# A change to a kernel

A Trainium2 kernel in raw Bass. Each change is traced through the code before it is run; then its result is given, and at the end why.

## The inputs

From the reference program:

~~~python
kernel_name = 'mk_vit_tower_d1_tok_img768_r4_924ded'
~~~

The reference program's inputs, by name, type and shape:

~~~text
x: float32 [8, 3, 128, 128]
L0_tok_gamma: float32 [3840]
L0_tok_beta: float32 [3840]
L0_tok_W: float32 [3840, 192]
L0_tok_b: float32 [192]
L0_attn_W_in: float32 [902, 192]
L0_attn_conv_w: float32 [512, 1, 4]
L0_attn_conv_b: float32 [512]
L0_attn_dt_bias: float32 [6]
L0_attn_A_log: float32 [6]
L0_attn_D_param: float32 [6]
L0_attn_norm_w: float32 [384]
L0_attn_W_out: float32 [192, 384]
L0_ffn_Ws: float32 [192, 9]
L0_ffn_bs: float32 [9]
L0_ffn_W1: float32 [9, 192, 768]
L0_ffn_b1: float32 [9, 768]
L0_ffn_W2: float32 [9, 768, 192]
L0_ffn_b2: float32 [9, 192]
~~~

## The kernel

This version passes the check below. Parts that the changes do not touch are left out, as marked.

~~~python
import concourse.bass as bass
from concourse import mybir
from contextlib import ExitStack
FP32 = mybir.dt.float32
I32 = mybir.dt.int32
U32 = mybir.dt.uint32
ALU = mybir.AluOpType
ACT = mybir.ActivationFunctionType
AX = mybir.AxisListType
P = 128
TOKENS, D = 512, 192
TILES = TOKENS // P
IMGS, SEQ = 8, 64
PATCH, CH = 16, 3
SHIFTS = 5
# ... lines 16 to 21 stand in the diff
TAPS = 4
XB = (0, 1, 2, 0)
YB = (3, 1, 2, 0)
NE, FF = 9, 768
NR = NE - 1
FC = FF // P
FH = FF // 2
KB = D - P
OVER = (TOKENS - 1) // P
SLOTS = NR + OVER
STEPS = TILES + NR
EPS = 1e-5
MAGIC = 0x5F3759DF
C_ID, C_STRICT, C_CUM = 0, P, 2 * P
C_MULT = 3 * P
C_IOTA = C_MULT + KT
# ... lines 38 to 41 left out
V_GAMMA, V_BETA = 0, SHIFTS * KT
V_TOKB = 2 * SHIFTS * KT
V_CW = V_TOKB + D
V_CB = V_CW + NC4 * TAPS
V_DTB = V_CB + NC4
# ... lines 47 to 49 left out
V_BS = V_NW + DI // P
V_N = V_BS + NE
def vit_tower(nc, xT_d, wtok_d, const_d, vec_d, win_d, wout_d, ws_d, b2_d, w1a_d, w1b_d, w2_d, rows_d, base_d, out_d):
    ctx = ExitStack()
    with ctx:
        def sb(name, shape, dt=FP32):
            return ctx.enter_context(nc.sbuf_tensor(name, shape, dt))
        def sem(name):
            return ctx.enter_context(nc.semaphore(name))
        cst = sb("cst", [P, C_N])
        vec = sb("vec", [P, V_N])
        win = sb("win", [DH, 2, 2 * DI + 2 * DS + NH])
        wout = sb("wout", [P, DI // P, D])
        ws = sb("ws", [P, 2, NE])
        b2 = sb("b2", [NE, D])
        w1 = sb("w1", [P, NE, 2, FF])
# ... lines 66 to 72 stand in the diff
            for d in dims:
                n *= d
            a = arena[:, place[0]:place[0] + n]
            place[0] += n
            if len(dims) == 2:
                a = a.rearrange("p (a b) -> p a b", b=dims[1])
            if len(dims) == 3:
                a = a.rearrange("p (a b c) -> p a b c", b=dims[1], c=dims[2])
            return a
# ... lines 82 to 88 stand in the diff
        yzT = acc[:, 0:3].rearrange("p a b -> p (a b)").rearrange("p (t c) -> p t c", c=DI)
        Ct = view(TOKENS)
        zs = view(TILES, DI)
        segr = view(2, NH, P)
        E = view(2, NH, P)
        x_tm = view(TILES, DI)
        xdt = view(TILES, DI)
        xD = view(TILES, DI)
# ... lines 97 to 105 stand in the diff
        u = sb("u", [P, TILES, D])
        uT = sb("uT", [P, 2, TOKENS])
        mv = sb("mv", [P, TILES, 2])
        bns = sb("bns", [P, TILES, 6])
        bna = sb("bna", [P, TILES, 2])
        var = sb("var", [P, TILES])
        rs_i = sb("rs_i", [P, TILES], I32)
        rs_y = sb("rs_y", [P, TILES])
        rs_t = sb("rs_t", [P, TILES])
        nmr = sb("nmr", [P, TILES])
        dtx = sb("dtx", [P, TILES, NH])
        dta = sb("dta", [P, TILES, NH])
# ... lines 118 to 122 left out
        ex = sb("ex", [P, TILES, NE])
        oh = sb("oh", [P, TILES, NE])
        coef = sb("coef", [P, TILES, NE])
        m4 = sb("m4", [P, TILES])
        p4 = sb("p4", [P, TILES])
        gate_sel = sb("gate_sel", [P, TILES])
        cnt = sb("cnt", [P, 2, TILES, NR])
        tot = sb("tot", [P, NR])
        more = sb("more", [P, NR, OVER])
        need = sb("need", [P, NR])
        end = sb("end", [P, NR])
        shift = sb("shift", [P, NR])
# ... lines 135 to 142 left out
        tok_u = sb("tok_u", [P, SLOTS], U32)
        tok_w = sb("tok_w", [P, SLOTS], U32)
        tok_f = sb("tok_f", [P, SLOTS])
        past = sb("past", [P, OVER, NR])
        who = sb("who", [P, OVER])
        who_i = sb("who_i", [P, OVER + 1], I32)
        s4 = sb("s4", [P, TILES])
        ps = ctx.enter_context(nc.psum_tensor("ps", [P, 8, 512], FP32))
        ident = cst[:, C_ID:C_ID + P]
# ... lines 152 to 154 left out
        before = cst[:, C_BEFORE:C_BEFORE + P]
        XC0 = DI + NH
        s_cst, s_vec, s_win, s_wout, s_small = (sem(n) for n in ("s_cst", "s_vec", "s_win", "s_wout", "s_small"))
        s_x = [sem(f"s_x{i}") for i in range(4)]
# ... lines 159 to 165 stand in the diff
        s_segr, s_seg, s_E, s_gt, s_gtm = (sem(n) for n in ("s_segr", "s_seg", "s_E", "s_gt", "s_gtm"))
        s_xt, s_xtm, s_xD, s_xdt, s_M = (sem(n) for n in ("s_xt", "s_xtm", "s_xD", "s_xdt", "s_M"))
        s_y, s_yz, s_ss, s_yt, s_ytc, s_o = (sem(n) for n in ("s_y", "s_yz", "s_ss", "s_yt", "s_ytc", "s_o"))
        s_wo, s_u2, s_u2t, s_u2c, s_lg = (sem(n) for n in ("s_wo", "s_u2", "s_u2t", "s_u2c", "s_lg"))
# ... lines 170 to 180 stand in the diff
        def l1_banks(s):
            return slice(2 * (s % 2), 2 * (s % 2) + 2)
        block = ctx.enter_context(nc.Block())
        @block.sync
        def _(sp):
            sp.dma_start(vec[:], vec_d).then_inc(s_vec, 16)
            for t in range(KT):
                sp.dma_start(wtok[:, t], wtok_d[t]).then_inc(s_wt[t], 16)
            sp.dma_start(win[:], win_d).then_inc(s_win, 16)
            sp.dma_start(wout[:], wout_d).then_inc(s_wout, 16)
            sp.dma_start(ws[:], ws_d).then_inc(s_small, 16)
            sp.dma_start(b2[:], b2_d).then_inc(s_small, 16)
            for e in range(NE):
                sp.dma_start(w1[0:P, e, 0], w1a_d[e]).then_inc(s_wr if e else s_w0, 16)
                sp.dma_start(w1[0:KB + 1, e, 1], w1b_d[e]).then_inc(s_wr if e else s_w0, 16)
# ... lines 196 to 202 stand in the diff
            spare = sp.value_load(who_i[0:1, OVER:OVER + 1], min_val=0, max_val=OVER)
            for o in range(OVER):
                with sp.If(spare < OVER - o):
                    e = sp.value_load(who_i[0:1, o:o + 1], min_val=1, max_val=NR)
                    sp.wait_ge(s_l2, STEPS + o if o else TILES)
                    sp.dma_start(w1[0:P, 0, 0], w1a_d[bass.ds(e, 1)]).then_inc(s_wo1, 16)
                    sp.dma_start(w1[0:KB + 1, 0, 1], w1b_d[bass.ds(e, 1)]).then_inc(s_wo1, 16)
                    sp.dma_start(w2[:, 0], w2_d[bass.ds(e, 1)]).then_inc(s_wo1, 16)
            sp.wait_ge(s_out, 16)
# ... lines 212 to 218 stand in the diff
            pool.wait_ge(s_wout, 16)
            for c in range(DI // P):
                pool.tensor_scalar(wout[:, c], wout[:, c], vec[:, V_NW + c:V_NW + c + 1], None,
                                   ALU.mult).then_inc(s_wo, 1)
            pool.wait_ge(s_cst, 16)
            for i in range(TILES):
# ... lines 225 to 227 left out
                a = adt[:, i, :].unsqueeze(2).to_broadcast([P, NH, P])
                c = cum.unsqueeze(1).to_broadcast([P, NH, P])
                pool.tensor_tensor(segr[:, i % 2], c, a, ALU.mult).then_inc(s_segr, 1)
            for i in range(TILES):
                pool.wait_ge(s_xtm, i + 1)
                dpar = vec[:, V_DPAR:V_DPAR + NH].unsqueeze(2).to_broadcast([P, NH, HD])
                x3 = x_tm[:, i].rearrange("p (h d) -> p h d", d=HD)
# ... lines 235 to 271 stand in the diff
                with pool.If(spare < OVER - o):
                    j = NR + o
# ... lines 274 to 282 stand in the diff
            def link(ins):
                done[0] += 1
                ins.then_inc(c_act, 1)
                act.wait_ge(c_act, done[0])
# ... lines 287 to 314 stand in the diff
                    act.activation(acc[0:DS, c], acc[0:DS, c], ACT.Silu).then_inc(s_xs, 1)
# ... lines 316 to 321 stand in the diff
                    act.wait_ge(s_y, i - 1)
                b = 4 + 2 * (i % 2)
                act.activation(E[:, i % 2].rearrange("p (g h) l -> p g (h l)", g=2), ps[:, b:b + 2, 0:DI],
                               ACT.Exp).then_inc(s_E, 1)
            decay(0)
            decay(1)
            for i in range(TILES):
                act.wait_ge(s_xt, i + 1)
                act.activation(x_tm[:, i], ps[:, XB[i], 0:DI], ACT.Copy).then_inc(s_xtm, 1)
            decay(2)
            decay(3)
            for i in range(TILES):
# ... lines 334 to 336 left out
                act.activation(segr[:, 0, 0:3].rearrange("p h l -> p (h l)"), x_tm[:, i], ACT.Square, accum_out=ss[:, i:i + 1]).then_inc(s_ss, 1)
                act.wait_ge(s_yt, i + 1)
                act.activation(yzT[:, i], ps[:, 4 + i, 0:DI], ACT.Copy).then_inc(s_ytc, 1)
            act.wait_ge(s_u2t, 2)
            act.activation(uT[:, 0], ps[:, 4], ACT.Copy).then_inc(s_u2c, 1)
            act.wait_ge(s_lgs, 1)
            act.activation(ex[:], lg[:], ACT.Exp).then_inc(s_ex, 1)
            def hidden(s):
                act.wait_ge(s_l1, s + 1)
                if s >= 2:
                    act.wait_ge(s_l2, s - 1)
                act.activation(hT[:, s % 2].rearrange("p (g f) -> p g f", g=2), ps[:, l1_banks(s), 0:FH],
# ... lines 349 to 355 stand in the diff
            for o in range(OVER):
                with act.If(spare < OVER - o):
                    hidden(STEPS + o)
        @block.vector
        def _(dve):
            done = [0]
            def link(ins):
                done[0] += 1
                ins.then_inc(c_dve, 1)
                dve.wait_ge(c_dve, done[0])
            def rsqrt(v, y):
# ... lines 367 to 417 stand in the diff
            dve.wait_ge(s_ea, 1)
            link(dve.scalar_tensor_tensor(dt[:], dtx[:], 0.0, dta[:], ALU.max, ALU.add))
            eab = ea[:].unsqueeze(1).to_broadcast([P, TILES, NH])
            dve.scalar_tensor_tensor(adt[:], dt[:], -1.0, eab, ALU.mult, ALU.mult).then_inc(s_adt, 1)
            for n in range(NC4):
                c = (n + 3) % NC4
                dve.wait_ge(s_cv0, n + 1)
                for k in range(1, TAPS):
                    w = vec[:, V_CW + c * TAPS + TAPS - 1 - k:V_CW + c * TAPS + TAPS - k]
                    a3 = acc[:, c].rearrange("p (b l) -> p b l", l=SEQ)[:, :, k:]
                    p3 = ps[:, c].rearrange("p (b l) -> p b l", l=SEQ)[:, :, 0:SEQ - k]
                    ins = dve.scalar_tensor_tensor(a3, p3, w, a3, ALU.mult, ALU.add)
                    if k < TAPS - 1:
                        link(ins)
                    else:
                        ins.then_inc(s_cv, 1)
            dve.wait_ge(s_gt, 1)
            cumb = cum.unsqueeze(1).to_broadcast([P, TILES, P])
            link(dve.tensor_tensor(GTm[:], ps[:, 3].rearrange("p (t l) -> p t l", l=P), cumb, ALU.mult))
            def mix(i):
                dve.wait_ge(s_E, i + 1)
                g = GTm[:, i].unsqueeze(1).to_broadcast([P, NH, P])
# ... lines 440 to 443 left out
                dve.tensor_tensor(o3, x3, dt[:, i].unsqueeze(2).to_broadcast([P, NH, HD]), ALU.mult).then_inc(s_xdt, 1)
            def gate(i):
                dve.wait_ge(s_y, i + 1)
                dve.wait_ge(s_xD, i + 1)
                link(dve.tensor_tensor(xD[:, i], ps[:, YB[i], 0:DI], xD[:, i], ALU.add))
                dve.wait_ge(s_zs, TILES)
                dve.tensor_tensor(x_tm[:, i], xD[:, i], zs[:, i], ALU.mult).then_inc(s_yz, 1)
# ... lines 451 to 457 left out
            gate(3)
            dve.wait_ge(s_ss, TILES)
            link(dve.tensor_scalar(var[:], ss[:], 1.0 / DI, EPS, ALU.mult, ALU.add))
# ... lines 461 to 467 stand in the diff
                                  ALU.mult, ALU.add).then_inc(s_u2, 1)
            dve.wait_ge(s_u2t, 2)
            dve.tensor_copy(uT[0:KB, 1], ps[0:KB, 5]).then_inc(s_u2c, 1)
            dve.wait_ge(s_lg, 1)
            bsb = vec[:, V_BS:V_BS + NE].unsqueeze(1).to_broadcast([P, TILES, NE])
            iob = iota.unsqueeze(1).to_broadcast([P, TILES, NE])
            def wide(a):
                return a.unsqueeze(2).to_broadcast([P, TILES, NE])
            link(dve.tensor_tensor(lg[:], ps[:, 7, 0:TILES * NE].rearrange("p (t e) -> p t e", e=NE), bsb, ALU.add))
            link(dve.tensor_reduce(m4[:], lg[:], AX.X, ALU.max))
            dve.tensor_tensor(lg[:], lg[:], wide(m4[:]), ALU.subtract).then_inc(s_lgs, 1)
            dve.wait_ge(s_lgs, 1)
            link(dve.tensor_scalar(oh[:], lg[:], 0.0, -float(NE), ALU.is_equal, ALU.mult))
            link(dve.tensor_tensor(oh[:], oh[:], iob, ALU.add))
# ... lines 482 to 487 stand in the diff
            totb = tot[:].unsqueeze(2).to_broadcast([P, NR, OVER])
            full = iota[:, 1:OVER + 1].unsqueeze(1).to_broadcast([P, NR, OVER])
            link(dve.tensor_scalar(tot[:], tot[:], 1.0 / P, None, ALU.mult))
            link(dve.tensor_tensor(more[:], totb, full, ALU.is_gt))
            link(dve.tensor_reduce(need[:], more[:], AX.X, ALU.add))
            link(dve.tensor_tensor_scan(end[:], ones[:, 0:NR], need[:], 0.0, ALU.mult, ALU.add))
            link(dve.tensor_tensor(shift[:], end[:], need[:], ALU.subtract))
            link(dve.tensor_tensor(shift[:], shift[:], iota[:, 0:NR], ALU.subtract))
            link(dve.tensor_scalar(shift[:], shift[:], float(P), float(P * (NR - 1)), ALU.mult, ALU.add))
# ... lines 497 to 499 left out
            link(dve.tensor_tensor(cnt[:, 0], cnt[:, 0], oh[:, :, 1:NE], ALU.mult))
            shiftb = shift[:].unsqueeze(1).to_broadcast([P, TILES, NR])
            link(dve.tensor_tensor(cnt[:, 1], shiftb, oh[:, :, 1:NE], ALU.mult))
            link(dve.tensor_reduce(rank[:], cnt[:], AX.X, ALU.add))
# ... lines 504 to 511 left out
            link(dve.scalar_tensor_tensor(f_hi[:], oh[:, :, 0], float(SLOTS + 1), s_hi[:], ALU.mult, ALU.add))
            io_s = cst[:, C_IOTA:C_IOTA + SLOTS].unsqueeze(1).to_broadcast([P, TILES, SLOTS])
            link(dve.tensor_tensor(tile1[:], io_s, f_hi[:].unsqueeze(2).to_broadcast([P, TILES, SLOTS]), ALU.is_equal))
# ... lines 515 to 522 left out
            link(dve.tensor_scalar(tok_u[:], tok1, -1.0, 0.0, ALU.add, ALU.max))
            link(dve.scalar_tensor_tensor(tok_f[:], tok1, -1.0, tok_f[:], ALU.add, ALU.add))
            dve.tensor_copy(tok_w[:], tok_f[:]).then_inc(s_idx, 1)
            io_n = cst[:, C_IOTA:C_IOTA + OVER].unsqueeze(2).to_broadcast([P, OVER, NR])
            link(dve.tensor_tensor(past[:], io_n, end[:].unsqueeze(1).to_broadcast([P, OVER, NR]), ALU.is_ge))
            link(dve.tensor_reduce(who[:], past[:], AX.X, ALU.add))
# ... lines 529 to 542 stand in the diff
                    dve.wait_ge(s_l1, TILES + j - 1)
                dve.tensor_copy(xr[:, j % 2, 0], ps[:, 6, 0:P]).then_inc(s_xr, 1)
# ... lines 545 to 568 stand in the diff
                if j:
                    result(j - 1)
            result(NR - 1)
            spare = dve.value_load(who_i[0:1, OVER:OVER + 1], min_val=0, max_val=OVER)
            for o in range(OVER):
                with dve.If(spare < OVER - o):
                    gathered(NR + o)
                    result(NR + o)
        @block.tensor
        def _(pe):
            mm = pe.matmul
# ... lines 580 to 605 stand in the diff
                    for k, cols in enumerate(parts):
                        last = pe.transpose(ps[0:cols.stop - cols.start, banks[k], i * P:(i + 1) * P], u[:, i, cols], ident)
                last.then_inc(turned, 2)
            pe.wait_ge(s_cst, 16)
# ... lines 610 to 624 stand in the diff
                pe.wait_ge(s_segr, i + 1)
                pe.wait_ge(s_zs, TILES)
                if i >= 2:
                    pe.wait_ge(s_E, i - 1)
                for g in range(2):
                    last = mm(ps[:, 4 + 2 * (i % 2) + g, 0:DI], strict,
                              segr[:, i % 2, 3 * g:3 * g + 3].rearrange("p h l -> p (h l)"), start=True, stop=True)
                last.then_inc(s_seg, 1)
            def ssd(i):
# ... lines 634 to 636 left out
                for n in range(NH):
                    last = mm(ps[:, YB[i], n * HD:(n + 1) * HD], E[:, i % 2, n], xdt[:, i, n * HD:(n + 1) * HD],
                              start=True, stop=True)
                last.then_inc(s_y, 1)
            def turn_y(i):
                pe.wait_ge(s_yz, i + 1)
                pe.wait_ge(s_E, 3 if i < 2 else 4)
                for c in range(DI // P):
                    last = pe.transpose(ps[:, 4 + i, c * P:(c + 1) * P], x_tm[:, i, c * P:(c + 1) * P], ident)
                last.then_inc(s_yt, 1)
            pe.wait_ge(s_xs, 2)
            for i in range(TILES):
                r = slice(i * P, (i + 1) * P)
                last = mm(ps[:, 3, r], acc[0:DS, 3, r], Ct[0:DS, r], start=True, stop=True)
            last.then_inc(s_gt, 1)
            segments(0)
            segments(1)
            pe.wait_ge(s_xs, NC4 + 1)
            for i in range(TILES):
                if i == 3:
                    pe.wait_ge(s_xtm, 1)
                for c in range(DI // P):
                    last = pe.transpose(ps[:, XB[i], c * P:(c + 1) * P], acc[:, c, i * P:(i + 1) * P], ident)
                last.then_inc(s_xt, 1)
# ... lines 661 to 670 left out
            pe.wait_ge(s_wo, DI // P)
            for i in range(TILES):
                pe.wait_ge(s_ytc, i + 1)
                for c in range(DI // P):
                    last = mm(ps[:, YB[i], 0:D], yzT[:, i, c * P:(c + 1) * P], wout[:, c],
                              start=(c == 0), stop=(c == DI // P - 1))
                last.then_inc(s_o, 1)
            turn(s_u2, (slice(0, P), slice(P, D)), (4, 5), s_u2t)
            pe.wait_ge(s_u2c, 2)
            pe.wait_ge(s_small, 32)
            for i in range(TILES):
                r = slice(i * P, (i + 1) * P)
                mm(ps[:, 7, i * NE:(i + 1) * NE], uT[:, 0, r], ws[:, 0], start=True, stop=False)
# ... lines 684 to 694 stand in the diff
                    xa, xb = xr[:, s % 2, 0], xr[0:KB + 1, s % 2, 1]
                else:
                    xa, xb = uT[:, 0, s * P:(s + 1) * P], uT[0:KB + 1, 1, s * P:(s + 1) * P]
                if s >= 2:
                    pe.wait_ge(s_gelu, s - 1)
                w = w1[:, expert(s)]
                for f in range(FC):
                    c = slice(f * P, (f + 1) * P)
                    o = ps[:, 2 * (s % 2) + f // 3, f % 3 * P:(f % 3 + 1) * P]
                    mm(o, w[:, 0, c], xa, start=True, stop=False)
                    last = mm(o, w[0:KB + 1, 1, c], xb, start=False, stop=True)
                last.then_inc(s_l1, 1)
            def down(s):
                pe.wait_ge(s_gelu, s + 1)
                if s >= 2:
                    pe.wait_ge(s_res, s - 1)
                for f in range(FC):
                    last = mm(ps[:, 4 + s % 2, 0:D], hT[:, s % 2, f * P:(f + 1) * P], w2[:, expert(s), f],
                              start=(f == 0), stop=(f == FC - 1))
# ... lines 714 to 720 stand in the diff
            mm(ps[:, 7, TILES * NR:2 * TILES * NR], ones[:], oh[:, :, 1:NE], start=True, stop=True).then_inc(s_rank, 1)
            hidden(1)
            down(0)
            hidden(2)
            pe.wait_ge(s_where, TILES)
            for i in range(TILES):
# ... lines 727 to 752 stand in the diff
                down(s - 1)
            down(STEPS - 1)
            pe.wait_ge(s_who, 1)
            spare = pe.value_load(who_i[0:1, OVER:OVER + 1], min_val=0, max_val=OVER)
            for o in range(OVER):
                with pe.If(spare < OVER - o):
                    turn_rows(NR + o)
                    pe.wait_ge(s_wo1, 48 * (o + 1))
                    hidden(STEPS + o)
                    down(STEPS + o)
def kernel(**inputs):
# ... lines 764 to 767 left out
    def wrap(rows):
        full = np.zeros((KT * P,) + rows.shape[1:], rows.dtype)
        full[:rows.shape[0]] = rows
        return np.moveaxis(full.reshape((KT, P) + rows.shape[1:]), 1, 0)
# ... lines 772 to 775 left out
    xT = wrap(cut.transpose(3, 2, 4, 0, 1).reshape(EXT * CH * EXT, TOKENS))
    offset = [(1, 1), (1, 0), (1, 2), (0, 1), (2, 1)]
    def spread(v):
        v = v.reshape((PATCH, PATCH, SHIFTS, CH) + v.shape[1:])
        out = np.zeros((SHIFTS, EXT, CH, EXT) + v.shape[4:], v.dtype)
# ... lines 781 to 783 left out
        return wrap(out.reshape((EXT * CH * EXT, SHIFTS) + v.shape[4:]))
    wtok = np.ascontiguousarray(spread(a["L0_tok_W"]).swapaxes(0, 1))
    gamma = spread(a["L0_tok_gamma"]).transpose(0, 2, 1).reshape(P, SHIFTS * KT)
    beta = spread(a["L0_tok_beta"]).transpose(0, 2, 1).reshape(P, SHIFTS * KT)
    def rows(v):
        return np.broadcast_to(v.reshape(1, -1), (P, v.size))
    def cols(v):
        v = v.reshape(-1, P, v.size // v.shape[0])
        return v.transpose(1, 0, 2).reshape(P, -1)
    vec = np.concatenate([gamma, beta, rows(a["L0_tok_b"]),
                          cols(a["L0_attn_conv_w"].reshape(-1, TAPS)), cols(a["L0_attn_conv_b"]),
                          rows(a["L0_attn_dt_bias"]), rows(a["L0_attn_A_log"]), rows(a["L0_attn_D_param"]),
                          cols(a["L0_attn_norm_w"]), rows(a["L0_ffn_bs"])], 1)
    w_in = a["L0_attn_W_in"].T
    z_end, xbc_end = DI, DI + DI + 2 * DS
    win = np.concatenate([w_in[:, :z_end], w_in[:, xbc_end:], w_in[:, z_end:xbc_end]], 1)
    win = win.reshape(2, DH, -1).transpose(1, 0, 2)
    wout = a["L0_attn_W_out"].T.reshape(DI // P, P, D).transpose(1, 0, 2)
# ... lines 802 to 815 left out
    data = dict(xT=xT, wtok=wtok, const=const, vec=vec, win=win, wout=wout, ws=ws, b2=a["L0_ffn_b2"],
# ... lines 817 to 822 left out
    args.append(nc.dram_tensor("expert_rows", (TOKENS, D), FP32, kind="Internal").ap())
    args.append(nc.dram_tensor("token_base", (TOKENS, D + 1), FP32, kind="Internal").ap())
# ... lines 825 to 828 left out
~~~

## The check

Each version is built for the chip and then run in the instruction-level simulator with its race detector on. The run must end, and the outputs must be finite and agree with the reference within bounds. A version can fail by a data race, a semaphore race, a deadlock, NaN or inf, wrong values, a read of memory that it has not written, or a refusal by the build. The simulator fills memory that was never written with NaN and refuses most reads of bytes that still belong to an earlier tile. The race detector takes semaphore waits and drains, with what follows from them, as order. Queue order serves between TensorE's matmuls and transposes, except in the row-tile case below; on another engine it does not order a compute instruction's write after an earlier compute instruction's read, whatever the distance. It also counts as data races, when nothing orders them, two engines on one PSUM bank and 32-partition quadrant, reads included; two matmuls from different row tiles of one tiling mode into one bank and quadrant; and two Pool instructions in which different Q7 cores both read or both write the same 16 partitions, the cores being counted from each operand's start partition. A wait on an engine's compute instruction covers its earlier compute instructions. Most reads of SBUF or PSUM bytes last written under another tensor's name are refused, padding included.

## Change 1, to the kernel above

~~~diff
--- before.py
+++ after.py
@@ -16,6 +16,8 @@
 FEATS = PATCH * PATCH * CH * SHIFTS
 EXT = PATCH + 2
 KT = 8
+QUADS = 4
+QW = P // QUADS
 DH = D // 2
 DI, DS, NH, HD = 384, 64, 6, 64
 NC4 = (DI + 2 * DS) // P
@@ -66,7 +68,10 @@
         w2 = sb("w2", [P, NE, FC, D])
         xr = sb("xr", [P, 2, 2, P])
         ones = sb("ones", [P, P])
-        arena = sb("arena", [P, 14728])
+        mean = sb("mean", [P, P])
+        part = sb("part", [P, 2 * D])
+        partx = sb("partx", [P, TOKENS])
+        arena = sb("arena", [P, 17800])
         place = [0]
         def view(*dims):
             n = 1
@@ -82,7 +87,7 @@
         wtok = view(KT, SHIFTS, D)
         xT = view(KT, TOKENS)
         wc = view(KT, D + 1)
-        xT2 = view(2, TOKENS)
+        xT2 = view(KT, TOKENS)
         csc = view(2 * D)
         place[0] = 0
         acc = view(NC4, TOKENS)
@@ -97,9 +102,9 @@
         GTm = view(TILES, P)
         place[0] = 0
         hT = view(2, FF)
-        xg = view(2, D)
-        y_s = view(2, D)
-        hb = view(2, D + 1)
+        xg = view(NR, D)
+        y_s = view(4, D)
+        hb = view(4, D + 1)
         pos1 = view(TILES, P)
         coefT = view(TOKENS)[0:NE]
         h = sb("h", [P, TILES, D + 2])
@@ -159,7 +164,8 @@
         s_wt = [sem(f"s_wt{t}") for t in range(KT)]
         s_w0, s_wr, s_wo1, s_lone = sem("s_w0"), sem("s_wr"), sem("s_wo1"), sem("s_lone")
         s_ones, s_wc, s_mult, s_sq = sem("s_ones"), sem("s_wc"), sem("s_mult"), sem("s_sq")
-        s_sqd, s_tok = sem("s_sqd"), sem("s_tok")
+        s_mean, s_w0g, s_tok, s_part, s_sums = (sem(n) for n in ("s_mean", "s_w0g", "s_tok", "s_part", "s_sums"))
+        s_dtz = sem("s_dtz")
         s_u, s_ut, s_utc = sem("s_u"), sem("s_ut"), sem("s_utc")
         s_xbc, s_z, s_cv0, s_cv, s_xs = (sem(n) for n in ("s_xbc", "s_z", "s_cv0", "s_cv", "s_xs"))
         s_dtx, s_sp, s_ea, s_zs, s_adt = (sem(n) for n in ("s_dtx", "s_sp", "s_ea", "s_zs", "s_adt"))
@@ -170,11 +176,12 @@
         s_lgs, s_ex, s_coef, s_ct, s_ctc = (sem(n) for n in ("s_lgs", "s_ex", "s_coef", "s_ct", "s_ctc"))
         s_rows, s_oh, s_rank, s_where, s_tok1, s_idx, s_who = (sem(n) for n in (
             "s_rows", "s_oh", "s_rank", "s_where", "s_tok1", "s_idx", "s_who"))
-        s_xg = [sem("s_xg0"), sem("s_xg1")]
+        s_xg = [sem(f"s_xg{j}") for j in range(NR)]
         s_xt2, s_xr, s_l1, s_gelu, s_l2, s_res = (sem(n) for n in ("s_xt2", "s_xr", "s_l1", "s_gelu", "s_l2", "s_res"))
-        s_hb, s_sc = [sem("s_hb0"), sem("s_hb1")], [sem("s_sc0"), sem("s_sc1")]
+        s_hb, s_sc = ([sem(f"{n}{j}") for j in range(4)] for n in ("s_hb", "s_sc"))
         s_base = sem("s_base")
         s_b2o, s_acc, s_out = (sem(n) for n in ("s_b2o", "s_acc", "s_out"))
+        s_bn = sem("s_bn")
         c_dve, c_act = sem("c_dve"), sem("c_act")
         def expert(s):
             return s - TILES + 1 if TILES <= s < STEPS else 0
@@ -196,7 +203,7 @@
                 sp.dma_start(w2[:, e], w2_d[e]).then_inc(s_wr if e else s_w0, 16)
             sp.wait_ge(s_u2, TILES)
             sp.dma_start(rows_d.rearrange("(i p) d -> p i d", p=P), u[:]).then_inc(s_rows, 16)
-            sp.wait_ge(s_acc, TILES)
+            sp.wait_ge(s_res, TILES)
             sp.dma_start(base_d.rearrange("(i p) d -> p i d", p=P), h[:, :, 0:D + 1]).then_inc(s_base, 16)
             sp.dma_start(out_d.rearrange("(i p) d -> p i d", p=P), h[:, :, 0:D]).then_inc(s_out, 16)
             sp.wait_ge(s_who, 1)
@@ -212,7 +219,8 @@
         @block.gpsimd
         def _(pool):
             pool.memset(ones[:], 1.0).then_inc(s_ones, 1)
-            pool.wait_ge(s_ones, 1)
+            pool.memset(mean[:], 1.0 / QW).then_inc(s_mean, 1)
+            pool.wait_ge(s_mean, 1)
             pool.memset(xr[KB:KB + 1, :, 1], 1.0).then_inc(s_lone, 1)
             pool.wait_ge(s_lone, 1)
             pool.wait_ge(s_vec, 16)
@@ -235,37 +243,35 @@
                 o3 = xD[:, i].rearrange("p (h d) -> p h d", d=HD)
                 pool.tensor_tensor(o3, x3, dpar, ALU.mult).then_inc(s_xD, 1)
             def gather(j):
-                if j >= 2:
-                    pool.wait_ge(s_xt2, j - 1)
-                pool.indirect_dma_start(xg[:, j % 2], None, rows_d,
-                                        bass.IndirectOffsetOnAxis(ap=tok_u[:, j:j + 1], axis=0)).then_inc(s_xg[j % 2], 16)
+                if j >= NR:
+                    pool.wait_ge(s_xt2, j - NR + 1)
+                pool.indirect_dma_start(xg[:, j % NR], None, rows_d,
+                                        bass.IndirectOffsetOnAxis(ap=tok_u[:, j:j + 1], axis=0)).then_inc(s_xg[j % NR], 16)
             def gather_base(j):
-                if j >= 2:
-                    pool.wait_ge(s_res, TILES + j - 1)
-                pool.indirect_dma_start(hb[:, j % 2], None, base_d,
-                                        bass.IndirectOffsetOnAxis(ap=tok_u[:, j:j + 1], axis=0)).then_inc(s_hb[j % 2], 16)
+                if j >= 4:
+                    pool.wait_ge(s_res, TILES + j - 3)
+                pool.indirect_dma_start(hb[:, j % 4], None, base_d,
+                                        bass.IndirectOffsetOnAxis(ap=tok_u[:, j:j + 1], axis=0)).then_inc(s_hb[j % 4], 16)
             def scatter(j):
                 pool.wait_ge(s_res, TILES + j + 1)
-                pool.indirect_dma_start(out_d, bass.IndirectOffsetOnAxis(ap=tok_w[:, j:j + 1], axis=0), y_s[:, j % 2], None,
-                                        bounds_check=TOKENS - 1, oob_is_err=False).then_inc(s_sc[j % 2], 16)
+                pool.indirect_dma_start(out_d, bass.IndirectOffsetOnAxis(ap=tok_w[:, j:j + 1], axis=0), y_s[:, j % 4], None,
+                                        bounds_check=TOKENS - 1, oob_is_err=False).then_inc(s_sc[j % 4], 16)
             pool.wait_ge(s_z, TILES)
             pool.wait_ge(s_xD, TILES)
             pool.memset(uT[KB:KB + 1, 1, :], 1.0).then_inc(s_lone, 1)
             pool.wait_ge(s_lone, 2)
             pool.wait_ge(s_rows, 16)
             pool.wait_ge(s_idx, 1)
-            gather(0)
-            gather(1)
+            for j in range(NR):
+                gather(j)
             pool.wait_ge(s_base, 16)
-            gather_base(0)
-            gather_base(1)
+            for j in range(4):
+                gather_base(j)
             pool.wait_ge(s_out, 16)
-            for j in range(2, NR):
-                gather(j)
-                scatter(j - 2)
-                gather_base(j)
-            scatter(NR - 2)
-            scatter(NR - 1)
+            for j in range(NR):
+                scatter(j)
+                if j + 4 < NR:
+                    gather_base(j + 4)
             pool.wait_ge(s_who, 1)
             spare = pool.value_load(who_i[0:1, OVER:OVER + 1], min_val=0, max_val=OVER)
             for o in range(OVER):
@@ -274,9 +280,9 @@
                     gather(j)
                     gather_base(j)
                     scatter(j)
-                    pool.wait_ge(s_sc[j % 2], 16 * (j // 2 + 1))
-            pool.wait_ge(s_sc[0], 16 * ((NR + 1) // 2))
-            pool.wait_ge(s_sc[1], 16 * (NR // 2))
+                    pool.wait_ge(s_sc[j % 4], 16 * (j // 4 + 1))
+            for n in range(4):
+                pool.wait_ge(s_sc[n], 16 * (NR // 4))
         @block.scalar
         def _(act):
             done = [0]
@@ -287,28 +293,28 @@
             act.dma_start(cst[:], const_d).then_inc(s_cst, 16)
             for g in range(KT // 2):
                 act.dma_start(xT[:, 2 * g:2 * g + 2], xT_d[:, 2 * g:2 * g + 2]).then_inc(s_x[g], 16)
+            act.wait_ge(s_vec, 16)
             for t in range(KT):
+                act.wait_ge(s_wt[t], 16)
+                act.activation(wc[:, t, 0:D], wtok[:, t, 0], ACT.Copy, scale=vec[:, V_GAMMA + t:V_GAMMA + t + 1]).then_inc(s_w0g, 1)
                 act.wait_ge(s_x[t // 2], 16)
-                if t >= 2:
-                    act.wait_ge(s_sqd, t - 1)
-                act.activation(xT2[:, t % 2], xT[:, t], ACT.Square).then_inc(s_sq, 1)
-            act.wait_ge(s_vec, 16)
+                act.activation(xT2[:, t], xT[:, t], ACT.Square).then_inc(s_sq, 1)
             act.activation(ea[:], vec[:, V_ALOG:V_ALOG + NH], ACT.Exp).then_inc(s_ea, 1)
+            act.wait_ge(s_tok, 1)
+            act.activation(partx[:], ps[:, 5], ACT.Copy).then_inc(s_part, 1)
             act.wait_ge(s_ut, 2)
             act.activation(uT[0:DH, 0], ps[0:DH, 5], ACT.Copy).then_inc(s_utc, 1)
-            for n in range(NC4):
+            act.wait_ge(s_dtx, 1)
+            link(act.activation(dta[:], dtx[:], ACT.Abs))
+            link(act.activation(dta[:], dta[:], ACT.Exp, scale=-1.0))
+            act.activation(dta[:], dta[:], ACT.Ln, bias=1.0).then_inc(s_sp, 1)
+            def last_tap(n):
                 c = (n + 3) % NC4
                 act.wait_ge(s_xbc, n + 1)
                 act.activation(acc[:, c], ps[:, c], ACT.Identity,
                                bias=vec[:, V_CB + c:V_CB + c + 1],
                                scale=vec[:, V_CW + c * TAPS + TAPS - 1:V_CW + c * TAPS + TAPS]).then_inc(s_cv0, 1)
-            act.wait_ge(s_dtx, 1)
-            link(act.activation(dta[:], dtx[:], ACT.Abs))
-            link(act.activation(dta[:], dta[:], ACT.Exp, scale=-1.0))
-            act.activation(dta[:], dta[:], ACT.Ln, bias=1.0).then_inc(s_sp, 1)
-            for i in range(TILES):
-                act.activation(zs[:, i], ps[:, 4 + i, 0:DI], ACT.Silu).then_inc(s_zs, 1)
-            for n in range(NC4):
+            def silu_conv(n):
                 c = (n + 3) % NC4
                 act.wait_ge(s_cv, n + 1)
                 if c == 3:
@@ -316,6 +322,19 @@
                     act.activation(Ct[0:DS, :], acc[DS:P, c], ACT.Silu).then_inc(s_xs, 1)
                 else:
                     act.activation(acc[:, c], acc[:, c], ACT.Silu).then_inc(s_xs, 1)
+            last_tap(0)
+            last_tap(1)
+            silu_conv(0)
+            last_tap(2)
+            silu_conv(1)
+            last_tap(3)
+            silu_conv(2)
+            act.wait_ge(s_z, 1)
+            act.activation(zs[:, 0], ps[:, 4, 0:DI], ACT.Silu).then_inc(s_zs, 1)
+            silu_conv(3)
+            for i in range(1, TILES):
+                act.wait_ge(s_z, i + 1)
+                act.activation(zs[:, i], ps[:, 4 + i, 0:DI], ACT.Silu).then_inc(s_zs, 1)
             def decay(i):
                 act.wait_ge(s_seg, i + 1)
                 if i >= 2:
@@ -349,7 +368,7 @@
                                ACT.Gelu).then_inc(s_gelu, 1)
             for s in range(STEPS):
                 hidden(s)
-                if s == TILES - 1:
+                if s == TILES - 2:
                     act.wait_ge(s_ct, 1)
                     act.activation(coefT[:], ps[0:NE, 7], ACT.Copy).then_inc(s_ctc, 1)
             spare = act.value_load(who_i[0:1, OVER:OVER + 1], min_val=0, max_val=OVER)
@@ -367,51 +386,69 @@
                 link(dve.tensor_scalar(rs_i[:], v.bitcast(I32), 1, None, ALU.logical_shift_right))
                 link(dve.tensor_scalar(y.bitcast(I32), rs_i[:], -1.0, float(MAGIC), ALU.mult, ALU.add))
                 for _ in range(3):
-                    link(dve.tensor_tensor(rs_t[:], y, y, ALU.mult))
+                    link(dve.scalar_tensor_tensor(rs_t[:], y, -0.5, y, ALU.mult, ALU.mult))
                     link(dve.tensor_tensor(rs_t[:], rs_t[:], v, ALU.mult))
-                    link(dve.tensor_scalar(rs_t[:], rs_t[:], -0.5, 1.5, ALU.mult, ALU.add))
-                    link(dve.tensor_tensor(y, y, rs_t[:], ALU.mult))
+                    link(dve.scalar_tensor_tensor(y, rs_t[:], 1.5, y, ALU.add, ALU.mult))
+            bn = [0]
             def layernorm():
                 for i in range(TILES):
-                    link(dve.bn_stats(bns[:, i], h[:, i, 0:D]))
+                    dve.wait_ge(c_dve, done[0] - TILES + 1 + i)
+                    dve.bn_stats(bns[:, i], h[:, i, 0:D]).then_inc(s_bn, 1)
                 for i in range(TILES):
-                    link(dve.bn_aggr(bna[:, i], bns[:, i]))
+                    bn[0] += 1
+                    dve.wait_ge(s_bn, bn[0])
+                    dve.bn_aggr(bna[:, i], bns[:, i]).then_inc(c_dve, 1)
+                done[0] += TILES
+                dve.wait_ge(c_dve, done[0])
                 link(dve.tensor_scalar(var[:], bna[:, :, 1], EPS, None, ALU.add))
                 rsqrt(var[:], rs_y[:])
                 link(dve.scalar_tensor_tensor(nmr[:], bna[:, :, 0], -1.0, rs_y[:], ALU.mult, ALU.mult))
             dve.wait_ge(s_cst, 16)
             dve.tensor_copy(wc[:, :, D], cst[:, C_MULT:C_MULT + KT]).then_inc(s_mult, 1)
             dve.wait_ge(s_vec, 16)
-            for t in range(KT):
-                dve.wait_ge(s_wt[t], 16)
-                for s in range(SHIFTS):
-                    g = vec[:, V_GAMMA + s * KT + t:V_GAMMA + s * KT + t + 1]
-                    if s == 0:
-                        link(dve.tensor_scalar(wc[:, t, 0:D], wtok[:, t, s], g, None, ALU.mult))
-                    elif s < SHIFTS - 1:
-                        link(dve.scalar_tensor_tensor(wc[:, t, 0:D], wtok[:, t, s], g, wc[:, t, 0:D], ALU.mult, ALU.add))
-                    else:
-                        dve.scalar_tensor_tensor(wc[:, t, 0:D], wtok[:, t, s], g, wc[:, t, 0:D],
-                                                 ALU.mult, ALU.add).then_inc(s_wc, 1)
+            for t0 in range(0, KT, 2):
+                for s in range(1, SHIFTS):
+                    for t in (t0, t0 + 1):
+                        g = vec[:, V_GAMMA + s * KT + t:V_GAMMA + s * KT + t + 1]
+                        if s == 1:
+                            dve.wait_ge(s_w0g, t + 1)
+                        else:
+                            dve.wait_ge(c_dve, done[0] - 1)
+                        ins = dve.scalar_tensor_tensor(wc[:, t, 0:D], wtok[:, t, s], g, wc[:, t, 0:D], ALU.mult, ALU.add)
+                        if s < SHIFTS - 1:
+                            done[0] += 1
+                            ins.then_inc(c_dve, 1)
+                        else:
+                            ins.then_inc(s_wc, 1)
             dve.wait_ge(s_tok, 1)
-            link(dve.tensor_copy(csc[:, 0:D], ps[:, 4, 0:D]))
-            link(dve.tensor_tensor(csc[:, D:2 * D], ps[:, 4, D:2 * D], vec[:, V_TOKB:V_TOKB + D], ALU.add))
-            link(dve.tensor_scalar(mv[:], ps[:, 0:TILES, D:D + 2], 1.0 / FEATS, None, ALU.mult))
+            dve.tensor_copy(part[:], ps[:, 4, 0:2 * D]).then_inc(s_part, 1)
+            dve.wait_ge(s_sums, 1)
+            dve.tensor_tensor(csc[:, D:2 * D], ps[:, 6, D:2 * D], vec[:, V_TOKB:V_TOKB + D], ALU.add).then_inc(c_dve, 1)
+            dve.tensor_copy(csc[:, 0:D], ps[:, 6, 0:D]).then_inc(c_dve, 1)
+            dve.tensor_scalar(mv[:, :, 1], ps[:, 7, 0:TILES], 1.0 / FEATS, None, ALU.mult).then_inc(c_dve, 1)
+            done[0] += 3
+            link(dve.tensor_scalar(mv[:, :, 0], ps[:, 0:TILES, D], 1.0 / FEATS, None, ALU.mult))
             link(dve.tensor_tensor(var[:], mv[:, :, 0], mv[:, :, 0], ALU.mult))
             link(dve.tensor_tensor(var[:], mv[:, :, 1], var[:], ALU.subtract))
             link(dve.tensor_scalar(var[:], var[:], 0.0, EPS, ALU.max, ALU.add))
             rsqrt(var[:], rs_y[:])
             link(dve.scalar_tensor_tensor(nmr[:], mv[:, :, 0], -1.0, rs_y[:], ALU.mult, ALU.mult))
             for i in range(TILES):
-                link(dve.scalar_tensor_tensor(h[:, i, 0:D], csc[:, 0:D], nmr[:, i:i + 1], csc[:, D:2 * D], ALU.mult, ALU.add))
-                link(dve.scalar_tensor_tensor(h[:, i, 0:D], ps[:, i, 0:D], rs_y[:, i:i + 1], h[:, i, 0:D], ALU.mult, ALU.add))
+                dve.scalar_tensor_tensor(h[:, i, 0:D], csc[:, 0:D], nmr[:, i:i + 1], csc[:, D:2 * D],
+                                         ALU.mult, ALU.add).then_inc(c_dve, 1)
+            done[0] += TILES
+            for i in range(TILES):
+                dve.wait_ge(c_dve, done[0] - TILES + 1 + i)
+                dve.scalar_tensor_tensor(h[:, i, 0:D], ps[:, i, 0:D], rs_y[:, i:i + 1], h[:, i, 0:D],
+                                         ALU.mult, ALU.add).then_inc(c_dve, 1)
+            done[0] += TILES
             layernorm()
             for i in range(TILES):
                 dve.tensor_scalar(u[:, i], h[:, i, 0:D], rs_y[:, i:i + 1], nmr[:, i:i + 1],
                                   ALU.mult, ALU.add).then_inc(s_u, 1)
             dve.wait_ge(s_ut, 2)
             dve.tensor_copy(uT[0:DH, 1], ps[0:DH, 6]).then_inc(s_utc, 1)
-            dve.wait_ge(s_z, TILES)
+            dve.wait_ge(s_dtz, 1)
             dtb = vec[:, V_DTB:V_DTB + NH].unsqueeze(1).to_broadcast([P, TILES, NH])
             dve.tensor_tensor(dtx[:], ps[:, 4:8, DI:DI + NH], dtb, ALU.add).then_inc(s_dtx, 1)
             dve.wait_ge(s_sp, 1)
@@ -461,7 +498,9 @@
             rsqrt(var[:], rs_y[:])
             for i in range(TILES):
                 dve.wait_ge(s_o, i + 1)
-                link(dve.scalar_tensor_tensor(h[:, i, 0:D], ps[:, YB[i], 0:D], rs_y[:, i:i + 1], h[:, i, 0:D], ALU.mult, ALU.add))
+                dve.scalar_tensor_tensor(h[:, i, 0:D], ps[:, YB[i], 0:D], rs_y[:, i:i + 1], h[:, i, 0:D],
+                                         ALU.mult, ALU.add).then_inc(c_dve, 1)
+            done[0] += TILES
             layernorm()
             for i in range(TILES):
                 dve.tensor_scalar(u[:, i], h[:, i, 0:D], rs_y[:, i:i + 1], nmr[:, i:i + 1],
@@ -482,6 +521,14 @@
             link(dve.tensor_reduce(m4[:], oh[:], AX.X, ALU.min))
             link(dve.tensor_scalar(m4[:], m4[:], float(NE), None, ALU.add))
             dve.tensor_tensor(oh[:], iob, wide(m4[:]), ALU.is_equal).then_inc(s_oh, 1)
+            dve.wait_ge(s_ex, 1)
+            link(dve.tensor_reduce(s4[:], ex[:], AX.X, ALU.add))
+            link(dve.reciprocal(p4[:], s4[:]))
+            link(dve.tensor_tensor(coef[:], oh[:], wide(p4[:]), ALU.mult))
+            link(dve.tensor_scalar(s4[:], p4[:], -1.0, 1.0, ALU.mult, ALU.add))
+            dve.tensor_tensor(coef[:, :, 0], coef[:, :, 0], s4[:], ALU.add).then_inc(s_coef, 1)
+            link(dve.tensor_tensor(gate_sel[:], p4[:], oh[:, :, 0], ALU.mult))
+            link(dve.tensor_tensor(h[:, :, D], p4[:], gate_sel[:], ALU.subtract))
             dve.wait_ge(s_rank, 1)
             link(dve.tensor_copy(cnt[:], ps[:, 7, 0:2 * TILES * NR].rearrange("p (a t e) -> p a t e", a=2, e=NR)))
             link(dve.tensor_reduce(tot[:], cnt[:, 1].rearrange("p t e -> p e t"), AX.X, ALU.add))
@@ -529,14 +576,6 @@
             link(dve.tensor_scalar(who_i[:, 0:OVER], who[:], 1.0, float(NR), ALU.add, ALU.min))
             dve.tensor_scalar(who_i[:, OVER:OVER + 1], end[:, NR - 1:NR], -1.0, float(OVER),
                               ALU.mult, ALU.add).then_inc(s_who, 1)
-            dve.wait_ge(s_ex, 1)
-            link(dve.tensor_reduce(s4[:], ex[:], AX.X, ALU.add))
-            link(dve.reciprocal(p4[:], s4[:]))
-            link(dve.tensor_tensor(coef[:], oh[:], wide(p4[:]), ALU.mult))
-            link(dve.tensor_scalar(s4[:], p4[:], -1.0, 1.0, ALU.mult, ALU.add))
-            dve.tensor_tensor(coef[:, :, 0], coef[:, :, 0], s4[:], ALU.add).then_inc(s_coef, 1)
-            link(dve.tensor_tensor(gate_sel[:], p4[:], oh[:, :, 0], ALU.mult))
-            link(dve.tensor_tensor(h[:, :, D], p4[:], gate_sel[:], ALU.subtract))
             def gathered(j):
                 dve.wait_ge(s_xt2, j + 1)
                 if j >= 2:
@@ -545,24 +584,28 @@
                 dve.tensor_copy(xr[0:KB, j % 2, 1], ps[0:KB, 6, P:2 * P]).then_inc(s_xr, 1)
             def first_result(i):
                 dve.wait_ge(s_l2, i + 1)
+                dve.wait_ge(s_acc, i + 1)
                 dve.scalar_tensor_tensor(h[:, i, 0:D], ps[:, 4 + i % 2, 0:D], coef[:, i, 0:1], h[:, i, 0:D],
                                          ALU.mult, ALU.add).then_inc(s_res, 1)
             def result(j):
                 dve.wait_ge(s_l2, TILES + j + 1)
-                if j >= 2:
-                    dve.wait_ge(s_sc[j % 2], 16 * (j // 2))
-                dve.wait_ge(s_hb[j % 2], 16 * (j // 2 + 1))
-                dve.scalar_tensor_tensor(y_s[:, j % 2], ps[:, 4 + j % 2, 0:D], hb[:, j % 2, D:D + 1], hb[:, j % 2, 0:D],
+                if j >= 4:
+                    dve.wait_ge(s_sc[j % 4], 16 * (j // 4))
+                b = hb[:, j % 4]
+                dve.wait_ge(s_hb[j % 4], 16 * (j // 4 + 1))
+                dve.scalar_tensor_tensor(y_s[:, j % 4], ps[:, 4 + j % 2, 0:D], b[:, D:D + 1], b[:, 0:D],
                                          ALU.mult, ALU.add).then_inc(s_res, 1)
+            def last_biases(n):
+                dve.wait_ge(s_b2o, n + 1)
+                for i in (2 * n, 2 * n + 1):
+                    dve.tensor_tensor(h[:, i, 0:D], h[:, i, 0:D], ps[:, 7, i % 2 * 256:i % 2 * 256 + D], ALU.add).then_inc(s_acc, 1)
+            last_biases(0)
             first_result(0)
+            last_biases(1)
             first_result(1)
             first_result(2)
             gathered(0)
             first_result(3)
-            dve.wait_ge(s_res, TILES)
-            for i in range(TILES):
-                dve.wait_ge(s_b2o, i // 2 + 1)
-                dve.tensor_tensor(h[:, i, 0:D], h[:, i, 0:D], ps[:, 7, i % 2 * 256:i % 2 * 256 + D], ALU.add).then_inc(s_acc, 1)
             for j in range(NR):
                 if j + 1 < NR:
                     gathered(j + 1)
@@ -580,26 +623,34 @@
             pe.wait_ge(s_ones, 1)
             pe.wait_ge(s_vec, 16)
             pe.wait_ge(s_mult, 1)
+            def quad(n, total, bank, cols, lhs, rhs):
+                q = n % QUADS
+                return mm(ps[q * QW:(q + 1) * QW, bank, cols], lhs.to_broadcast([P, QW]), rhs,
+                          start=(n < QUADS), stop=(n >= total - QUADS), skip_group_check=True, tile_position=(0, q * QW))
+            pe.wait_ge(s_mean, 1)
             for t in range(KT):
-                pe.wait_ge(s_wt[t], 16)
-                for s in range(SHIFTS):
-                    b = vec[:, V_BETA + s * KT + t:V_BETA + s * KT + t + 1].to_broadcast([P, P])
-                    mm(ps[:, 4, D:2 * D], b, wtok[:, t, s], start=(t == 0 and s == 0),
-                       stop=(t == KT - 1 and s == SHIFTS - 1), skip_group_check=True)
                 pe.wait_ge(s_wc, t + 1)
-                mm(ps[:, 4, 0:D], ones[:], wc[:, t, 0:D], start=False, stop=(t == KT - 1),
-                   skip_group_check=True)
                 pe.wait_ge(s_x[t // 2], 16)
                 for i in range(TILES):
                     mm(ps[:, i, 0:D + 1], xT[:, t, i * P:(i + 1) * P], wc[:, t], start=(t == 0),
                        stop=(t == KT - 1), skip_group_check=True)
-                pe.wait_ge(s_sq, t + 1)
-                for i in range(TILES):
-                    last = mm(ps[:, i, D + 1:D + 2], xT2[:, t % 2, i * P:(i + 1) * P], wc[:, t, D:D + 1],
-                              start=False, stop=(t == KT - 1), skip_group_check=True)
-                last.then_inc(s_sqd, 1)
-                if t == KT - 1:
-                    mm(ps[:, 7, 0:1], ones[:, :], ones[:, 0:1], start=True, stop=True).then_inc(s_tok, 1)
+                if t % QUADS < QUADS - 1:
+                    continue
+                for n in range(t - QUADS + 1, t + 1):
+                    for s in range(SHIFTS):
+                        b = vec[:, V_BETA + s * KT + n:V_BETA + s * KT + n + 1]
+                        quad(n * SHIFTS + s, KT * SHIFTS, 4, slice(D, 2 * D), b, wtok[:, n, s])
+                for n in range(t - QUADS + 1, t + 1):
+                    quad(n, KT, 4, slice(0, D), ones[:, 0:1], wc[:, n, 0:D])
+                for n in range(t - QUADS + 1, t + 1):
+                    pe.wait_ge(s_sq, n + 1)
+                    last = quad(n, KT, 5, slice(0, TOKENS), wc[:, n, D:D + 1], xT2[:, n])
+            last.then_inc(s_tok, 1)
+            pe.wait_ge(s_part, 2)
+            mm(ps[:, 6, 0:2 * D], mean[:], part[:], start=True, stop=True)
+            for i in range(TILES):
+                last = mm(ps[:, 7, i:i + 1], partx[:, i * P:(i + 1) * P], mean[:, 0:1], start=True, stop=True)
+            last.then_inc(s_sums, 1)
             def turn(produced, parts, banks, turned):
                 for i in range(TILES):
                     pe.wait_ge(produced, i + 1)
@@ -610,15 +661,21 @@
             turn(s_u, (slice(0, DH), slice(DH, D)), (5, 6), s_ut)
             pe.wait_ge(s_utc, 2)
             pe.wait_ge(s_win, 16)
+            for i in range(TILES):
+                for k in range(2):
+                    last = mm(ps[:, 4 + i, DI:XC0], uT[0:DH, k, i * P:(i + 1) * P], win[:, k, DI:XC0],
+                              start=(k == 0), stop=(k == 1))
+            last.then_inc(s_dtz, 1)
             for n in range(NC4):
                 c = (n + 3) % NC4
                 for k in range(2):
                     last = mm(ps[:, c], win[:, k, XC0 + c * P:XC0 + (c + 1) * P], uT[0:DH, k],
                               start=(k == 0), stop=(k == 1))
                 last.then_inc(s_xbc, 1)
+            pe.wait_ge(s_dtx, 1)
             for i in range(TILES):
                 for k in range(2):
-                    last = mm(ps[:, 4 + i, 0:XC0], uT[0:DH, k, i * P:(i + 1) * P], win[:, k, 0:XC0],
+                    last = mm(ps[:, 4 + i, 0:DI], uT[0:DH, k, i * P:(i + 1) * P], win[:, k, 0:DI],
                               start=(k == 0), stop=(k == 1))
                 last.then_inc(s_z, 1)
             def segments(i):
@@ -684,11 +741,11 @@
                 last = mm(ps[:, 7, i * NE:(i + 1) * NE], uT[0:KB, 1, r], ws[0:KB, 1], start=False, stop=True)
             last.then_inc(s_lg, 1)
             def turn_rows(j):
-                pe.wait_ge(s_xg[j % 2], 16 * (j // 2 + 1))
+                pe.wait_ge(s_xg[j % NR], 16 * (j // NR + 1))
                 if j:
                     pe.wait_ge(s_xr, 2 * j)
-                pe.transpose(ps[:, 6, 0:P], xg[:, j % 2, 0:P], ident)
-                pe.transpose(ps[0:KB, 6, P:2 * P], xg[:, j % 2, P:D], ident).then_inc(s_xt2, 1)
+                pe.transpose(ps[:, 6, 0:P], xg[:, j % NR, 0:P], ident)
+                pe.transpose(ps[0:KB, 6, P:2 * P], xg[:, j % NR, P:D], ident).then_inc(s_xt2, 1)
             def hidden(s):
                 if s >= TILES:
                     pe.wait_ge(s_xr, 2 * (s - TILES + 1))
@@ -714,7 +771,6 @@
                 last.then_inc(s_l2, 1)
             pe.wait_ge(s_w0, 48)
             pe.wait_ge(s_lone, 2)
-            pe.wait_ge(s_lgs, 1)
             hidden(0)
             pe.wait_ge(s_oh, 1)
             mm(ps[:, 7, 0:TILES * NR], before, oh[:, :, 1:NE], start=True, stop=True)
@@ -727,26 +783,25 @@
                 last = mm(ps[:, 7, 128:128 + SLOTS], pos1[:, i], tile1[:, i], start=(i == 0), stop=(i == TILES - 1))
             last.then_inc(s_tok1, 1)
             down(1)
-            hidden(3)
             pe.wait_ge(s_idx, 1)
             pe.wait_ge(s_coef, 1)
             for i in range(TILES):
                 last = pe.transpose(ps[0:NE, 7, i * P:(i + 1) * P], coef[:, i], ident)
             last.then_inc(s_ct, 1)
+            hidden(3)
+            def last_biases(n):
+                for i in (2 * n, 2 * n + 1):
+                    last = mm(ps[:, 7, i % 2 * 256:i % 2 * 256 + D], coefT[:, i * P:(i + 1) * P], b2[:],
+                              start=True, stop=True)
+                last.then_inc(s_b2o, 1)
+            pe.wait_ge(s_ctc, 1)
+            last_biases(0)
             down(2)
-            pe.wait_ge(s_ctc, 1)
-            for i in range(2):
-                last = mm(ps[:, 7, i * 256:i * 256 + D], coefT[:, i * P:(i + 1) * P], b2[:], start=True, stop=True)
-            last.then_inc(s_b2o, 1)
+            pe.wait_ge(s_acc, 2)
+            last_biases(1)
             turn_rows(0)
             pe.wait_ge(s_wr, 48 * NR)
             for s in range(TILES, STEPS):
-                if s == TILES + 1:
-                    pe.wait_ge(s_acc, 2)
-                    for i in range(2, TILES):
-                        last = mm(ps[:, 7, i % 2 * 256:i % 2 * 256 + D], coefT[:, i * P:(i + 1) * P], b2[:],
-                                  start=True, stop=True)
-                    last.then_inc(s_b2o, 1)
                 hidden(s)
                 if s + 1 < STEPS:
                     turn_rows(s + 1 - TILES)
~~~

### Trace

1. The diff, hunk by hunk.
   - Constants QUADS=4 and QW=32 are new.
   - `mean`, `part` and `partx` are new tensors. The arena grows to 17800 words and xT2 to KT slots. xg gets 8 slots, y_s and hb get 4 each.
   - Semaphores s_mean, s_w0g, s_part, s_sums, s_dtz and s_bn are new. s_xg has 8 entries, s_hb and s_sc have 4.
   - Sync: the base and output DMAs wait on s_res instead of s_acc.
   - Pool: a memset of mean, and deeper gather and scatter slots.
   - ACT: shift 0 of wc, squares into xT2, the partx copy, and a new order of taps, silu and z. The coefT copy comes after hidden(2).
   - DVE: a shorter rsqrt, an overlapped layernorm, pairwise wc, part/csc/mv, an early coef block, and biases before first_result.
   - PE: `quad` into banks 4 and 5, sums into banks 6 and 7, dt columns before z, coef transposes and biases moved, turn_rows on 8 slots.

2. Arena sums in words. First layout: wtok 7680, xT to 11776, wc (8·193=1544) to 13320, xT2 (4096) to 17416, csc (384) to 17800. This equals the new size exactly. Last layout: hT 1536, xg to 3072, y_s to 3840, hb to 4612, pos1 to 5124, coefT to 5636. It overlays acc, Ct, zs, segr and four words of E. The gathers wait on s_rows, which follows s_u2, after every reader of those views. The large printed tensors come to roughly 200 KB of about 208 KB. cst and some small tensors are left out, so an exact total cannot be formed.

3. ACT to DVE on wc. ACT does `act.activation(wc[:, t, 0:D], ...).then_inc(s_w0g, 1)` after s_vec and s_wt[t]. At s=1 DVE waits `s_w0g, t + 1`. Columns 0:D are disjoint from column D, which DVE's copy writes. PE dropped its own s_wt wait, but s_wc follows s_w0g, which follows s_wt, so wtok is landed for PE. ordered.

4. DVE pair t0=0, counting by hand from done=0. Does each accumulate wait for its predecessor on the same slice?
   - s=1: t=0 is increment 1 and t=1 is increment 2.
   - s=2: t=0 waits 1, becomes 3. t=1 waits 2, becomes 4.
   - s=3: t=0 waits 3, becomes 5. t=1 waits 4, becomes 6.
   - s=4, t=0: `dve.wait_ge(c_dve, done[0] - 1)` waits 5, which is its predecessor. It takes the branch `ins.then_inc(s_wc, 1)`, so done stays 6.
   - s=4, t=1: done-1 is again 5. Its predecessor on wc[:, 1] is increment 6.

5. Does anything else order those two? The instruction numbered 6 reads and writes wc[:, 1, 0:D]. The s=4, t=1 instruction reads and writes the same bytes. Between them lies only the s=4, t=0 instruction, and DVE waits neither on its s_wc nor on value 6. A wait for 5 covers instructions up to the fifth only. The Trainium skill's VectorE page says the drain between ops does not make a same-engine dependence safe. It also reports that one intervening op removed the stale read on silicon. The check, however, takes waits and drains as order, and says queue order never puts a write after an earlier read on this engine, at any distance. Here the write of s=4 follows the read of s=3 on the same bytes, so this is an unordered pair. The middle pair t0=4 starts at done=12: s=3 ends at 18 and the last step waits 17. The last pair, t0=6, ends at 24 and waits 23. All four pairs show it.

6. `quad` operands: output partitions 32q, tile position (0, 32q), K=128, 32 columns. These are column tiles of the same rows, so no row-tile conflict arises in bank 4 or 5. The stationary broadcast of a [P,1] slice is only a zero step in a later dim.

7. Written bits in bank 4. At t=3 the beta group runs indices 0..19 into columns D:2D, with start on indices 0..3. Then `quad(n, KT, 4, slice(0, D), ...)` for n=0..3 has start true in each quadrant. The PSUM page says a start clears the bits of the whole 2 KiB bank in the quadrants written. Columns D:2D lose their bits. At t=7 beta index 20 (q=0, start false) overwrites, and the same happens for indices 21..23. The half-sum of beta chunks 0..3 is lost. csc[D:2D] is wrong unless beta is zero, and the printed part does not show the drawn beta. This is a second finding, about values.

8. Bank 5 holds one group per quadrant: n=0..3 start, n=4..7 accumulate. ACT copies it and DVE copies bank 4, both after s_tok, in different banks. PE waits s_part 2 and writes banks 6 and 7. Mean is 1/32 over 128 partitions holding 4 quadrants of equal rows, giving the sum of the four partials. correct.

9. csc and mv: three increments, then the link waits for all four. Each second h write waits done-3+i, its own first write. In layernorm bn_stats i waits done-3+i, the matching h write, and bn_aggr waits s_bn per tile. The final wait covers all. The rsqrt algebra y·(1.5−0.5·v·y²) is kept.

10. dt/z: PE writes columns DI:XC0 of banks 4..7 and increments s_dtz. DVE reads them, then PE waits s_dtx before z. A start on 0:DI clears bits, not data already consumed. ACT waits s_dtx before last_tap(0). DVE needs only s_dtz, s_sp and s_ea, so there is no cycle.

11. Bias order: last_biases(0) needs s_ctc, which ACT gives after hidden(2). s_ct comes before PE's hidden(3). down(2) needs s_res 1, from first_result(0), after s_acc 1. last_biases(1) needs s_acc 2, and DVE waits s_b2o 2 after first_result(0). No loop of waits. h[:, :, D] is written before s_res, so the base DMA sees it.

12. Slots: gather_base(j+4) follows scatter(j), which waits s_res TILES+j+1. Result j from 4 to 7 waits s_sc[j%4] at 16, and turn_rows(j) for j < NR waits its own s_xg[j]. Result j≥4 waits s_sc[j%4] at 16, and turn_rows(j) waits its own s_xg[j]. The final waits are 32 on each of four. consistent.

13. Weighing. The stale target of the s=4 wait for the odd t is fixed in the code and present on every schedule, early in the kernel. The beta overwrite comes later and shows only at the output comparison, and depends on beta. The forecast is a data race on wc in DVE's pairwise accumulation; wrong values would follow if the detector let that pair go.

Verdict before the run: it fails with a data race (chance of passing: 9 in 100).

### Result

The version failed with a data race.

~~~text
RaceCondition: Single-core race (core 0)
READ(arena) without proper synchronization with prior op WRITE(arena) which is DVE instruction #7, but this READ is only synchronized with DVE instructions through #6.
Prior Instruction I-581 : DVE TensorScalarPtr wait:S[c_dve]>=4 out=[dt.float32@arena_set+11969:[[17800, 128], [1, 192]]] in=[dt.float32@arena_set+1536:[[17800, 128], [1, 192]], dt.float32@vec_set+25:[[322, 128], [1, 1]], dt.float32@arena_set+11969:[[17800, 128], [1, 192]]] op0=AluOpType.mult reverse0=False op1=AluOpType.add reverse1=False apply_transpose=False is_tensor_scalar_addr=False is_scalar_tensor_tensor=True is_tensor_tensor_scan=False negate_second_output=False  update:S[c_dve]++1
Current Instruction I-585 : DVE TensorScalarPtr wait:S[c_dve]>=5 out=[dt.float32@arena_set+11969:[[17800, 128], [1, 192]]] in=[dt.float32@arena_set+1728:[[17800, 128], [1, 192]], dt.float32@vec_set+33:[[322, 128], [1, 1]], dt.float32@arena_set+11969:[[17800, 128], [1, 192]]] op0=AluOpType.mult reverse0=False op1=AluOpType.add reverse1=False apply_transpose=False is_tensor_scalar_addr=False is_scalar_tensor_tensor=True is_tensor_tensor_scan=False negate_second_output=False  update:S[s_wc]++1
~~~

## Trying a fix

Steps 4 and 5 found it: I-581, DVE #7 after the `wc` copy, makes `c_dve` increment 6; I-585 at 11969 = 11776 + 193, `wc[:, 1]`, waits 5, covering #6. It must wait 6. Step 7's second start in bank 4 needs mending too.

~~~diff
--- before.py
+++ after.py
@@ -414,5 +414,5 @@
                             dve.wait_ge(s_w0g, t + 1)
                         else:
-                            dve.wait_ge(c_dve, done[0] - 1)
+                            dve.wait_ge(c_dve, done[0] if s == SHIFTS - 1 and t > t0 else done[0] - 1)
                         ins = dve.scalar_tensor_tensor(wc[:, t, 0:D], wtok[:, t, s], g, wc[:, t, 0:D], ALU.mult, ALU.add)
                         if s < SHIFTS - 1:
@@ -624,8 +624,8 @@
             pe.wait_ge(s_vec, 16)
             pe.wait_ge(s_mult, 1)
-            def quad(n, total, bank, cols, lhs, rhs):
+            def quad(n, total, bank, cols, lhs, rhs, clear=True):
                 q = n % QUADS
                 return mm(ps[q * QW:(q + 1) * QW, bank, cols], lhs.to_broadcast([P, QW]), rhs,
-                          start=(n < QUADS), stop=(n >= total - QUADS), skip_group_check=True, tile_position=(0, q * QW))
+                          start=(clear and n < QUADS), stop=(n >= total - QUADS), skip_group_check=True, tile_position=(0, q * QW))
             pe.wait_ge(s_mean, 1)
             for t in range(KT):
@@ -642,5 +642,5 @@
                         quad(n * SHIFTS + s, KT * SHIFTS, 4, slice(D, 2 * D), b, wtok[:, n, s])
                 for n in range(t - QUADS + 1, t + 1):
-                    quad(n, KT, 4, slice(0, D), ones[:, 0:1], wc[:, n, 0:D])
+                    quad(n, KT, 4, slice(0, D), ones[:, 0:1], wc[:, n, 0:D], False)
                 for n in range(t - QUADS + 1, t + 1):
                     pe.wait_ge(s_sq, n + 1)
~~~

The odd slice's last accumulate now waits 6, 12, 18 and 24, each already issued, so no deadlock follows. In bank 4 the first four beta matmuls clear all four quadrants; the `wc` sums then overwrite at n 0 to 3, add at 4 to 7, and leave the beta bits set. Counts and space stay. The risk is a later fault that the early stop hid, in the moved biases, slots or left-out lines. Chance of passing: 83 in 100.

The patched version passed the check.

The run confirms that the patched version passes, though it was not run on a chip. The patch cures the fault: the added wait asks only for the predecessor on the odd slice, and the pairwise interleaving and quadrant tiling stay. It gives up nothing of the change. The bank 4 hunk was not tested alone, so the pass does not show that the check would have failed without it. In the message's count the `wc` copy is DVE #1, so I-581, which is #7, is the sixth accumulate after the copy, not the seventh.

## Why change 1 failed

The check takes waits and drains as order, and a wait covers nothing after the instruction it counts to. One instruction standing between on the same engine does not replace the wait. Before the change, `link` waited for each earlier step on `wc`.

Harm on a chip is unclear. The VectorE page says the drain does not make such a read safe, yet measured that one intervening DVE op removed the stale read, and here one stands between. Not run on a chip.

The trace in hindsight. The forecast was right, and step 4 decided it. Step 5 rests the finding on "the write of s=4 follows the read of s=3". That pair is also unordered, but the message names the read after the write, which step 5 describes without singling out.

Step 2 left the total space open because the width of `cst` (`C_N`) and some small tensors are unprinted. The build reached simulation, which settles it for this check.

Step 7's second fault stands in the failing version by the code: the start in columns 0:D clears the bits of D:2D. The patched version removes that start. Its effect on values was not run alone, and the drawn beta is not printed.

To carry over. When chained accumulations on one engine are interleaved and their waits use a fixed distance behind a counter, recount each wait that comes after an instruction that signals another semaphore, because that instruction leaves the counter where it was.
